# LayerNorm statistics, key-gate scaling and residual base: work moved between VectorE, GpSimd and ScalarE in the fused attention and expert block

A Trainium2 kernel in raw Bass, reviewed for correctness before it was run.

## The reference

~~~python
import numpy as np
import jax
import jax.numpy as jnp
def _softmax(x, axis=-1):
    return jax.nn.softmax(x, axis=axis)
def _gelu(x):
    return jax.nn.gelu(x, approximate=True)
def _silu(x):
    return jax.nn.silu(x)
def _sigmoid(x):
    return jax.nn.sigmoid(x)
def _layernorm(x, axis=-1, eps=1e-05):
    m = jnp.mean(x, axis=axis, keepdims=True)
    v = jnp.var(x, axis=axis, keepdims=True)
    return (x - m) / jnp.sqrt(v + eps)
def _scatter_add(tgt, idx, src, axis=0):
    return tgt.at[idx].add(src)
def _segment_sum(src, seg, n):
    return jax.ops.segment_sum(src, seg, n)
kernel_name = 'mk_prb_d1_jaxref_r8_142960'
def setup_inputs(seed: int=0):
    np.random.seed(seed)
    _w = jnp.asarray
    def _L0_attn_setup():
        import jax, jax.numpy as jnp
        import numpy as np
        D_MODEL = 128
        LN_EPS = 1e-05
        DEN_EPS = 1e-06
        def _layer_norm(x, g, b):
            mu = jnp.mean(x, axis=-1, keepdims=True)
            var = jnp.mean(jnp.square(x - mu), axis=-1, keepdims=True)
            return (x - mu) * jax.lax.rsqrt(var + LN_EPS) * g + b
        key = jax.random.key(seed)
        ks = jax.random.split(key, 7)
        s = 1.0 / np.sqrt(D_MODEL)
        x = jax.random.normal(ks[0], (4, 256, D_MODEL), dtype=jnp.float32)
        qkv_w = jax.random.uniform(ks[1], (D_MODEL, 3 * D_MODEL), jnp.float32, -s, s)
        qkv_b = jax.random.uniform(ks[2], (3 * D_MODEL,), jnp.float32, -s, s)
        gate_w = jax.random.uniform(ks[3], (D_MODEL, D_MODEL), jnp.float32, -s, s)
        gate_b = jax.random.uniform(ks[4], (D_MODEL,), jnp.float32, -s, s)
        ln_g = jnp.ones((D_MODEL,), jnp.float32)
        ln_b = jnp.zeros((D_MODEL,), jnp.float32)
        return {'x': x, 'qkv_w': qkv_w, 'qkv_b': qkv_b, 'gate_w': gate_w, 'gate_b': gate_b, 'ln_g': ln_g, 'ln_b': ln_b}
    _L0_attn_in = _L0_attn_setup()
    def _L0_ffn_setup():
        import jax, jax.numpy as jnp
        import numpy as np
        B, T, D, E, FF, K = (4, 128, 128, 8, 256, 2)
        SINKHORN_ITERS = 3
        def _sinkhorn(log_alpha, iters=SINKHORN_ITERS):
            for _ in range(iters):
                log_alpha = log_alpha - jax.nn.logsumexp(log_alpha, axis=-1, keepdims=True)
                log_alpha = log_alpha - jax.nn.logsumexp(log_alpha, axis=-2, keepdims=True)
            gates = jnp.exp(log_alpha)
            return gates / (jnp.sum(gates, axis=-1, keepdims=True) + 1e-08)
        key = jax.random.key(seed)
        ks = jax.random.split(key, 7)
        scale = 0.02
        return {'x': jax.random.normal(ks[0], (B, T, D), dtype=jnp.float32), 'router_w': jax.random.normal(ks[1], (E, D), dtype=jnp.float32) * scale, 'router_b': jnp.zeros((E,), dtype=jnp.float32), 'temperature': jnp.ones((1,), dtype=jnp.float32) * 0.5, 'wg': jax.random.normal(ks[2], (E, D, FF), dtype=jnp.float32) * scale, 'wp': jax.random.normal(ks[3], (E, D, FF), dtype=jnp.float32) * scale, 'wo': jax.random.normal(ks[4], (E, FF, D), dtype=jnp.float32) * scale}
    _L0_ffn_in = _L0_ffn_setup()
    _d = {'L0_attn_x': _L0_attn_in['x'], 'L0_attn_qkv_w': _L0_attn_in['qkv_w'], 'L0_attn_qkv_b': _L0_attn_in['qkv_b'], 'L0_attn_gate_w': _L0_attn_in['gate_w'], 'L0_attn_gate_b': _L0_attn_in['gate_b'], 'L0_attn_ln_g': _L0_attn_in['ln_g'], 'L0_attn_ln_b': _L0_attn_in['ln_b'], 'L0_ffn_router_w': _L0_ffn_in['router_w'], 'L0_ffn_router_b': _L0_ffn_in['router_b'], 'L0_ffn_temperature': _L0_ffn_in['temperature'], 'L0_ffn_wg': _L0_ffn_in['wg'], 'L0_ffn_wp': _L0_ffn_in['wp'], 'L0_ffn_wo': _L0_ffn_in['wo']}
    _x0 = _d['L0_attn_x']
    _d['L0_attn_x'] = jax.random.normal(jax.random.fold_in(jax.random.key(seed), 1), (8, 1024, 128), dtype=_x0.dtype)
    del _x0
    return _d
def reference(L0_attn_x, L0_attn_qkv_w, L0_attn_qkv_b, L0_attn_gate_w, L0_attn_gate_b, L0_attn_ln_g, L0_attn_ln_b, L0_ffn_router_w, L0_ffn_router_b, L0_ffn_temperature, L0_ffn_wg, L0_ffn_wp, L0_ffn_wo):
    def _L0_attn_ref(x, qkv_w, qkv_b, gate_w, gate_b, ln_g, ln_b):
        import jax, jax.numpy as jnp
        import numpy as np
        D_MODEL = 128
        LN_EPS = 1e-05
        DEN_EPS = 1e-06
        def _layer_norm(x, g, b):
            mu = jnp.mean(x, axis=-1, keepdims=True)
            var = jnp.mean(jnp.square(x - mu), axis=-1, keepdims=True)
            return (x - mu) * jax.lax.rsqrt(var + LN_EPS) * g + b
        B, T, D = x.shape
        xn = _layer_norm(x, ln_g, ln_b)
        qkv = xn @ qkv_w + qkv_b
        q, k, v = jnp.split(qkv, 3, axis=-1)
        gate = jax.nn.sigmoid(xn @ gate_w + gate_b)
        k = k * gate
        q = jax.nn.elu(q) + 1.0
        k = jax.nn.elu(k) + 1.0
        attn = jnp.einsum('btd,bsd->bts', q, k)
        mask = jnp.tril(jnp.ones((T, T), dtype=attn.dtype))
        attn = attn * mask
        out_num = jnp.einsum('bts,bsd->btd', attn, v)
        k_cumsum = jnp.cumsum(k, axis=1)
        out_den = jnp.sum(q * k_cumsum, axis=-1, keepdims=True) + DEN_EPS
        return out_num / out_den
    def _L0_ffn_ref(x, router_w, router_b, temperature, wg, wp, wo):
        import jax, jax.numpy as jnp
        import numpy as np
        B, T, D, E, FF, K = (4, 128, 128, 8, 256, 2)
        SINKHORN_ITERS = 3
        def _sinkhorn(log_alpha, iters=SINKHORN_ITERS):
            for _ in range(iters):
                log_alpha = log_alpha - jax.nn.logsumexp(log_alpha, axis=-1, keepdims=True)
                log_alpha = log_alpha - jax.nn.logsumexp(log_alpha, axis=-2, keepdims=True)
            gates = jnp.exp(log_alpha)
            return gates / (jnp.sum(gates, axis=-1, keepdims=True) + 1e-08)
        temp = jnp.maximum(temperature, 0.1)
        scores = (jnp.einsum('btd,ed->bte', x, router_w) + router_b) / temp
        gates = _sinkhorn(scores)
        topk_vals, topk_idx = jax.lax.top_k(gates, K)
        topk_gates = topk_vals / (jnp.sum(topk_vals, axis=-1, keepdims=True) + 1e-08)
        g = jax.nn.relu(jnp.einsum('btd,edf->btef', x, wg))
        p = jnp.einsum('btd,edf->btef', x, wp)
        all_out = jnp.einsum('btef,efd->bted', g * p, wo)
        gathered = jnp.take_along_axis(all_out, topk_idx[..., None], axis=2)
        expert_out = jnp.sum(gathered * topk_gates[..., None], axis=2)
        return x + expert_out
    x = L0_attn_x
    xn = _layernorm(x, axis=-1)
    x = x + _L0_attn_ref(xn, L0_attn_qkv_w, L0_attn_qkv_b, L0_attn_gate_w, L0_attn_gate_b, L0_attn_ln_g, L0_attn_ln_b) + _L0_ffn_ref(xn, L0_ffn_router_w, L0_ffn_router_b, L0_ffn_temperature, L0_ffn_wg, L0_ffn_wp, L0_ffn_wo)
    return x
_drawn_inputs = setup_inputs
def setup_inputs(seed=0):
    import zlib
    import numpy as np
    out = dict(_drawn_inputs(seed))
    spreads = {'L0_attn_ln_g': (1.0, 0.6), 'L0_attn_ln_b': (0.0, 0.691), 'L0_ffn_router_b': (0.0, 0.8)}
    factors = {'L0_attn_gate_w': 64.0,
     'L0_attn_gate_b': 64.0,
     'L0_ffn_router_w': 8.0,
     'L0_ffn_wg': 8.0,
     'L0_ffn_wp': 8.0,
     'L0_ffn_wo': 8.0,
     'L0_attn_qkv_w': 3.398,
     'L0_attn_qkv_b': 5.718}
    for name, (base, spread) in spreads.items():
        noise = np.random.default_rng([zlib.crc32(name.encode()), seed]).standard_normal(out[name].shape)
        drawn = base * np.exp(spread * noise) if base else spread * noise
        out[name] = jnp.asarray(drawn.astype(out[name].dtype))
    for name, factor in factors.items():
        out[name] = (out[name] * factor).astype(out[name].dtype)
    return out
~~~

## The kernel before

This version passed the check below.

~~~python
from contextlib import ExitStack
import concourse.bass as bass
from concourse import mybir
F32 = mybir.dt.float32
ALU = mybir.AluOpType
ACT = mybir.ActivationFunctionType
AX_X = mybir.AxisListType.X
LN_EPS = 1e-5
DEN_EPS = 1e-6
GATE_EPS = 1e-8
SINKHORN_ITERS = 3
TEMP_MIN = 0.1
BIG = 4.0
def sparse_block_kernel(nc, x, qkv_w, qkv_b, gate_w, gate_b, ln_g, ln_b,
                        router_w, router_b, temperature, wg, wp, wo, out):
    P = nc.NUM_PARTITIONS
    B, T, D = x.shape
    E, _, FF = wg.shape
    C = T // P
    NT = B * C
    G = 4
    GW = G * P
    NG = NT // G
    GB = C // G
    D1 = D + 1
    FB = FF // P
    assert D == P and C == 8 and GB == 2 and FB == 2
    x_view = x.rearrange("b (c p) d -> b p c d", p=P)
    out_view = out.rearrange("b (c p) d -> p (b c) d", p=P)
    with ExitStack() as ctx:
        def sb(name, shape, dt=F32):
            return ctx.enter_context(nc.sbuf_tensor(name, shape, dt))
        def sem(name):
            return ctx.enter_context(nc.semaphore(name))
        xs = sb("xs", [P, NT, D])
        zT = sb("zT", [P, NT, P])
        ident = sb("ident", [P, P])
        ones = sb("ones", [P, P])
        causal = sb("causal", [P, P])
        mean = sb("mean", [P, NT])
        rstd1 = sb("rstd1", [P, NT])
        std2 = sb("std2", [P, NT])
        mr = sb("mr", [P, NT])
        r1p = sb("r1p", [P, NT])
        gate = sb("gate", [P, NT, E])
        w_raw = sb("w_raw", [P, 4 * D])
        w_in = sb("w_in", [P, 4 * D])
        g_col = sb("g_col", [P, 1])
        b_col = sb("b_col", [P, 1])
        b_wide = sb("b_wide", [P, P])
        bias_in = sb("bias_in", [P, 4])
        bias_col = sb("bias_col", [P, 4])
        hbg = sb("hbg", [P, 1])
        bv_raw = sb("bv_raw", [P, D])
        bv = sb("bv", [P, D])
        rw_raw = sb("rw_raw", [E, D])
        rwT = sb("rwT", [P, E])
        rb = sb("rb", [P, E])
        temp = sb("temp", [P, 1])
        temp_c = sb("temp_c", [P, 1])
        rtemp = sb("rtemp", [P, 1])
        w_gp = sb("w_gp", [P, E, 2 * FF])
        w_o = sb("w_o", [P, E, FB, D])
        stats = sb("stats", [P, C, 6])
        mv = sb("mv", [P, C, 2])
        va = sb("va", [P, 2, C])
        ra = sb("ra", [P, C])
        v2 = sb("v2", [P, C])
        sq = sb("sq", [P, 2, C])
        rs = sb("rs", [P, 2, C])
        r12 = sb("r12", [P, C])
        z = sb("z", [P, 2, G, D])
        zTg = sb("zTg", [P, 2, G, P])
        rA = sb("rA", [P, NT, E])
        rB = sb("rB", [P, NT, E])
        rC = sb("rC", [P, NT, E])
        rank = sb("rank", [P, E])
        t64 = sb("t64", [P, NT])
        u64 = sb("u64", [P, NT])
        v64 = sb("v64", [P, NT])
        cmax = sb("cmax", [NT, 1])
        diag = sb("diag", [NT, NT])
        th = sb("th", [P, GW])
        sg = sb("sg", [P, GW])
        kg = sb("kg", [P, GW])
        ek = sb("ek", [P, GW])
        rk = sb("rk", [P, GW])
        eq = sb("eq", [P, GW])
        rq = sb("rq", [P, GW])
        kp = sb("kp", [P, 2, G, P])
        qp = sb("qp", [P, 2, G, P])
        v1 = sb("v1", [P, 2, G, D1])
        ktok = sb("ktok", [P, G, P])
        scores = sb("scores", [P, 2, G, P])
        state = sb("state", [P, C, D1])
        den = sb("den", [P, G])
        rden = sb("rden", [P, G])
        xT = sb("xT", [P, 2, P])
        relu = sb("relu", [P, 2, FF])
        h = sb("h", [P, 2, FF])
        hT = sb("hT", [P, 2, FB, P])
        psum = ctx.enter_context(nc.psum_tensor("psum", [P, 8, 512], F32))
        x_in = [sem("x_in0"), sem("x_in1")]
        w_loaded = sem("w_loaded")
        ew_loaded = sem("ew_loaded")
        const_ready = sem("const_ready")
        prep_pe = sem("prep_pe")
        prep_dve = sem("prep_dve")
        stat_step = sem("stat_step")
        sqrt_in = sem("sqrt_in")
        sqrt_out = sem("sqrt_out")
        z_ready = sem("z_ready")
        zT_ready = sem("zT_ready")
        zT_saved = sem("zT_saved")
        zT_kept = sem("zT_kept")
        logit_ready = sem("logit_ready")
        logit_saved = sem("logit_saved")
        route_dve = sem("route_dve")
        route_act = sem("route_act")
        route_pe = sem("route_pe")
        base_ready = sem("base_ready")
        za_ready = sem("za_ready")
        g_ready = sem("g_ready")
        k_ready = sem("k_ready")
        q_ready = sem("q_ready")
        v_ready = sem("v_ready")
        th_done = sem("th_done")
        sg_done = sem("sg_done")
        kg_done = sem("kg_done")
        ek_done = sem("ek_done")
        rk_done = sem("rk_done")
        kp_done = sem("kp_done")
        rq_done = sem("rq_done")
        qp_done = sem("qp_done")
        v_saved = sem("v_saved")
        a_ready = sem("a_ready")
        a_masked = sem("a_masked")
        kt_ready = sem("kt_ready")
        kt_saved = sem("kt_saved")
        s_ready = sem("s_ready")
        s_saved = sem("s_saved")
        o_ready = sem("o_ready")
        o_used = sem("o_used")
        rden_step = sem("rden_step")
        attn_done = sem("attn_done")
        xT_ready = sem("xT_ready")
        gu_ready = sem("gu_ready")
        relu_done = sem("relu_done")
        h_done = sem("h_done")
        hT_ready = sem("hT_ready")
        hT_saved = sem("hT_saved")
        wo_done = sem("wo_done")
        y_added = sem("y_added")
        stored = sem("stored")
        def wait(eng, s, value):
            if not isinstance(value, int) or value > 0:
                eng.wait_ge(s, value)
        def loop_and_last(eng, n, body):
            with eng.Fori(0, n - 1) as i:
                body(i, False)
            body(n - 1, True)
        WQ, WK, WV, WG = (slice(i * D, (i + 1) * D) for i in range(4))
        PAIRS = B // 2
        ROUND = 11
        ROW_SHIFTED, ROW_SUMMED, TOKEN_MAX, DIAG, COL_SHIFTED, COL_SUMMED = 2, 3, 5, 7, 9, 10
        def route_step(s, place=0):
            return 2 + ROUND * s + place
        block = ctx.enter_context(nc.Block())
        @block.sync
        def _(sp):
            with sp.Fori(0, PAIRS) as i:
                for j in range(2):
                    sp.wait_ge(x_in[j], 16 * i)
                    sp.dma_start(xs[:, bass.ds((2 * i + j) * C, C), :], x_view[bass.ds(2 * i + j, 1)]
                                 .rearrange("a p c d -> p (a c) d")).then_inc(x_in[j], 16)
            sp.dma_start(w_gp[:, :, 0:FF], wg.rearrange("e d f -> d e f")).then_inc(ew_loaded, 16)
            sp.dma_start(w_gp[:, :, FF:2 * FF], wp.rearrange("e d f -> d e f")).then_inc(ew_loaded, 16)
            sp.dma_start(w_o[:, :, :, :], wo.rearrange("e (b p) d -> p e b d", p=P)).then_inc(ew_loaded, 16)
            with sp.Fori(0, NT // 2) as i:
                sp.wait_ge(y_added, 2 * i + 2)
                sp.dma_start(out_view[:, bass.ds(2 * i, 2), :], xs[:, bass.ds(2 * i, 2), :]).then_inc(stored, 16)
            sp.wait_ge(stored, 16 * (NT // 2))
        @block.gpsimd
        def _(pool):
            pool.memset(ones[:], 1.0).then_inc(const_ready, 1)
            pool.memset(ident[:], 0.0).then_inc(const_ready, 1)
            pool.memset(causal[:], 1.0).then_inc(const_ready, 1)
            pool.memset(v1[:], 1.0).then_inc(const_ready, 1)
            pool.iota(rank[:], pattern=[[-1, E]], base=E, channel_multiplier=0,
                      allow_small_or_imprecise_dtypes=True).then_inc(const_ready, 1)
            pool.wait_ge(const_ready, 5)
            pool.affine_select(out=ident[:], in_=ident[:], compare_op=ALU.not_equal, fill=1.0, base=0,
                               pattern=[[-1, P]], channel_multiplier=1).then_inc(const_ready, 1)
            pool.affine_select(out=causal[:], in_=causal[:], compare_op=ALU.is_ge, fill=0.0, base=0,
                               pattern=[[1, P]], channel_multiplier=-1).then_inc(const_ready, 1)
            with pool.Fori(0, PAIRS) as i:
                for gl in range(2 * GB):
                    n = 2 * GB * i + gl
                    pool.wait_ge(zT_saved, n + 1)
                    pool.tensor_copy(zT[:, bass.ds(n * G, G), :], zTg[:, gl % 2]).then_inc(zT_kept, 1)
            def fetch_zT(n, hb):
                wait(pool, v_ready, n - 1)
                pool.tensor_copy(zTg[:, hb], zT[:, bass.ds(n * G, G), :]).then_inc(za_ready, 1)
            def group(n, hb, is_last):
                pool.wait_ge(th_done, n + 1)
                wait(pool, kg_done, n)
                pool.tensor_scalar(sg[:], th[:], 0.5, 0.5, ALU.mult, ALU.add).then_inc(sg_done, 1)
                pool.wait_ge(kg_done, n + 1)
                wait(pool, kp_done, n)
                pool.tensor_scalar(rk[:], kg[:], 0.0, None, ALU.max).then_inc(rk_done, 1)
                if not is_last:
                    fetch_zT(n + 1, 1 - hb)
                for t in range(G):
                    ti = n * G + t
                    last = pool.tensor_scalar(xs[:, bass.ds(ti, 1), :], xs[:, bass.ds(ti, 1), :],
                                              r1p[:, bass.ds(ti, 1)], mr[:, bass.ds(ti, 1)],
                                              ALU.mult, ALU.subtract)
                last.then_inc(base_ready, 1)
            pool.wait_ge(zT_kept, NG)
            pool.wait_ge(logit_ready, B)
            pool.wait_ge(prep_dve, 6)
            fetch_zT(0, 0)
            group(0, 0, False)
            def pair(m, is_last):
                group(2 * m + 1, 1, is_last)
                if not is_last:
                    group(2 * m + 2, 0, False)
            with pool.Fori(0, NG // 2 - 1) as m:
                pair(m, False)
            pair(NG // 2 - 1, True)
            def tile(i, j):
                wait(pool, gu_ready, (i - 1) * E)
                pool.tensor_copy(xT[:, j, :], zT[:, bass.ds(i, 1), :]).then_inc(xT_ready, 1)
            tile(0, 0)
            tile(1, 1)
            with pool.Fori(1, NT // 2) as i:
                for j in range(2):
                    tile(2 * i + j, j)
        @block.scalar
        def _(act):
            act.dma_start(w_raw[:, 0:3 * D], qkv_w).then_inc(w_loaded, 16)
            act.dma_start(w_raw[:, WG], gate_w).then_inc(w_loaded, 16)
            act.dma_start(g_col[:], ln_g.rearrange("(p a) -> p a", a=1)).then_inc(w_loaded, 16)
            act.dma_start(b_col[:], ln_b.rearrange("(p a) -> p a", a=1)).then_inc(w_loaded, 16)
            act.dma_start(bias_in[:, 0:3], qkv_b.rearrange("(a p) -> p a", p=P), allow_slow_non_contiguous=True).then_inc(w_loaded, 16)
            act.dma_start(bias_in[:, 3:4], gate_b.rearrange("(p a) -> p a", a=1)).then_inc(w_loaded, 16)
            act.dma_start(bv_raw[:], qkv_b[2 * D:3 * D].partition_broadcast(P)).then_inc(w_loaded, 16)
            act.dma_start(rw_raw[:], router_w).then_inc(w_loaded, 16)
            act.dma_start(rb[:], router_b.partition_broadcast(P)).then_inc(w_loaded, 16)
            act.dma_start(temp[:], temperature.partition_broadcast(P)).then_inc(w_loaded, 16)
            with act.Fori(0, PAIRS) as i:
                for gl in range(2 * GB):
                    n = 2 * GB * i + gl
                    if gl % GB == 0:
                        b = 2 * i + gl // GB
                        act.wait_ge(sqrt_in, b + 1)
                        act.activation(sq[:], va[:], ACT.Sqrt).then_inc(sqrt_out, 1)
                    act.wait_ge(zT_ready, n + 1)
                    wait(act, zT_kept, n - 1)if gl >= 2 else act.wait_ge(zT_kept, 4 * i)
                    act.wait_ge(logit_ready, (2 * i + gl // GB))
                    act.activation(zTg[:, gl % 2], psum[:, gl % 2, :].rearrange("p (g t) -> p g t", g=G),
                                   ACT.Copy).then_inc(zT_saved, 1)
            for s in range(SINKHORN_ITERS):
                act.wait_ge(route_dve, route_step(s, ROW_SHIFTED))
                act.activation(rB[:], rA[:], ACT.Exp).then_inc(route_act, 1)
                act.wait_ge(route_dve, route_step(s, ROW_SUMMED))
                act.activation(u64[:], t64[:], ACT.Ln).then_inc(route_act, 1)
                act.wait_ge(route_dve, route_step(s, COL_SHIFTED))
                act.activation(rB[:], rA[:], ACT.Exp).then_inc(route_act, 1)
                act.wait_ge(route_pe, 3 * s + 3)
                act.activation(u64[:], psum[:, 2, 0:NT], ACT.Ln).then_inc(route_act, 1)
            act.wait_ge(route_dve, route_step(SINKHORN_ITERS))
            act.activation(rB[:], rC[:], ACT.Exp).then_inc(route_act, 1)
            def tanh_gate(n):
                act.wait_ge(g_ready, n + 1)
                wait(act, sg_done, n)
                act.activation(th[:], psum[:, 0, :], ACT.Tanh, bias=hbg[:], scale=0.5).then_inc(th_done, 1)
            def exp_query(n):
                act.wait_ge(q_ready, n + 1)
                wait(act, qp_done, n)
                act.activation(eq[:], psum[:, 2, :], ACT.Exp, bias=bias_col[:, 0:1])
                act.activation(rq[:], psum[:, 2, :], ACT.Relu, bias=bias_col[:, 0:1]).then_inc(rq_done, 1)
            def exp_key(n):
                act.wait_ge(kg_done, n + 1)
                wait(act, kp_done, n)
                act.activation(ek[:], kg[:], ACT.Exp).then_inc(ek_done, 1)
            def copy_state(b, hb, c):
                cb = G * hb + c
                if cb == C - 1:
                    return
                act.wait_ge(s_ready, (C - 1) * b + cb + 1)
                wait(act, o_ready, GB * b + hb + (1 if cb + 1 == G else 0))
                act.activation(state[:, cb + 1, :], psum[:, 5, 0:D1], ACT.Copy).then_inc(s_saved, 1)
            def batch(b, is_last):
                for hb in range(GB):
                    n = GB * b + hb
                    ahead = not (is_last and hb == GB - 1)
                    act.wait_ge(kt_ready, n + 1)
                    wait(act, s_ready, (C - 1) * b + G * hb)
                    act.activation(ktok[:], psum[:, 3, :].rearrange("p (g t) -> p g t", g=G), ACT.Copy)\
                       .then_inc(kt_saved, 1)
                    copy_state(b, hb, 0)
                    if ahead:
                        tanh_gate(n + 1)
                    copy_state(b, hb, 1)
                    copy_state(b, hb, 2)
                    if ahead:
                        exp_query(n + 1)
                        exp_key(n + 1)
                    copy_state(b, hb, 3)
            act.wait_ge(prep_dve, 6)
            tanh_gate(0)
            exp_query(0)
            exp_key(0)
            loop_and_last(act, B, batch)
            def saved_hT(k, kb):
                act.wait_ge(hT_ready, k + 1)
                wait(act, wo_done, k - 1)
                act.activation(hT[:, kb], psum[:, 2 + kb, 0:FF].rearrange("p (b t) -> p b t", b=FB),
                               ACT.Copy).then_inc(hT_saved, 1)
            def expert(i, e, first):
                k = i * E + e
                act.wait_ge(gu_ready, k + 1)
                wait(act, h_done, k - 1)
                act.activation(relu[:, e % 2, :], psum[:, e % 2, 0:FF], ACT.Relu,
                               scale=gate[:, bass.ds(i, 1), e]).then_inc(relu_done, 1)
                if not first:
                    saved_hT(k - 1, (e - 1) % 2)
            for e in range(E):
                expert(0, e, e == 0)
            with act.Fori(1, NT) as i:
                for e in range(E):
                    expert(i, e, False)
            saved_hT(NT * E - 1, 1)
        @block.vector
        def _(dve):
            dve.wait_ge(w_loaded, 16 * 10)
            dve.wait_ge(const_ready, 7)
            dve.tensor_scalar(w_in[:], w_raw[:], g_col[:], None, ALU.mult).then_inc(prep_dve, 1)
            dve.tensor_scalar(b_wide[:], ones[:], b_col[:], None, ALU.mult).then_inc(prep_dve, 1)
            dve.wait_ge(prep_pe, 1)
            dve.tensor_tensor(bias_col[:], psum[:, 0, 0:4], bias_in[:], ALU.add).then_inc(prep_dve, 1)
            dve.tensor_tensor(bv[:], psum[:, 1, 0:D], bv_raw[:], ALU.add)
            dve.tensor_copy(rwT[:], psum[:, 2, 0:E])
            dve.tensor_scalar(temp_c[:], temp[:], TEMP_MIN, None, ALU.max).then_inc(prep_dve, 1)
            dve.wait_ge(prep_dve, 4)
            dve.tensor_scalar(hbg[:], bias_col[:, 3:4], 0.5, None, ALU.mult)
            dve.reciprocal(rtemp[:], temp_c[:]).then_inc(prep_dve, 1)
            STEPS = 2 * 7
            with dve.Fori(0, PAIRS) as i:
                for j in range(2):
                    b = 2 * i + j
                    done = STEPS * i + 7 * j
                    tiles = bass.ds(b * C, C)
                    dve.wait_ge(x_in[j], 16 * (i + 1))
                    for c in range(C):
                        last = dve.bn_stats(stats[:, c, :], xs[:, bass.ds(b * C + c, 1), :]
                                            .rearrange("p a d -> p (a d)"))
                    last.then_inc(stat_step, 1)
                    dve.wait_ge(stat_step, done + 1)
                    for c in range(C):
                        last = dve.bn_aggr(mv[:, c, :], stats[:, c, :])
                    last.then_inc(stat_step, 1)
                    dve.wait_ge(stat_step, done + 2)
                    dve.tensor_scalar(va[:, 0, :], mv[:, :, 1], LN_EPS, None, ALU.add).then_inc(stat_step, 1)
                    dve.tensor_copy(mean[:, tiles], mv[:, :, 0])
                    dve.wait_ge(stat_step, done + 3)
                    dve.reciprocal(ra[:], va[:, 0, :]).then_inc(stat_step, 1)
                    dve.wait_ge(stat_step, done + 4)
                    dve.tensor_tensor(v2[:], mv[:, :, 1], ra[:], ALU.mult).then_inc(stat_step, 1)
                    dve.wait_ge(stat_step, done + 5)
                    dve.tensor_scalar(va[:, 1, :], v2[:], LN_EPS, None, ALU.add).then_inc(sqrt_in, 1)
                    dve.wait_ge(sqrt_out, b + 1)
                    dve.reciprocal(rs[:], sq[:]).then_inc(stat_step, 1)
                    dve.tensor_copy(std2[:, tiles], sq[:, 1, :])
                    dve.wait_ge(stat_step, done + 6)
                    dve.tensor_tensor(r12[:], rs[:, 0, :], rs[:, 1, :], ALU.mult).then_inc(stat_step, 1)
                    dve.tensor_copy(rstd1[:, tiles], rs[:, 0, :])
                    dve.wait_ge(stat_step, done + 7)
                    for gl in range(GB):
                        n = GB * b + gl
                        dve.wait_ge(zT_ready, GB * b)
                        for t in range(G):
                            c = G * gl + t
                            last = dve.tensor_scalar(z[:, gl, t, :],
                                                     xs[:, bass.ds(b * C + c, 1), :].rearrange("p a d -> p (a d)"),
                                                     mv[:, c, 0:1], r12[:, c:c + 1], ALU.subtract, ALU.mult)
                        last.then_inc(z_ready, 1)
                    dve.wait_ge(logit_ready, b + 1)
                    dve.tensor_tensor(gate[:, tiles, :], psum[:, 2 + j, 0:C * E].rearrange("p (c e) -> p c e", e=E),
                                      std2[:, tiles].unsqueeze(2).to_broadcast([P, C, E]), ALU.mult)\
                       .then_inc(logit_saved, 1)
            chain = [0]
            def link(ins):
                chain[0] += 1
                ins.then_inc(route_dve, 1)
                dve.wait_ge(route_dve, chain[0])
            def over_e(a):
                return a.unsqueeze(2).to_broadcast([P, NT, E])
            def by_batch(a):
                return a.rearrange("p (b c) e -> p b c e", c=C)
            def over_c(a):
                return a.rearrange("p (b e) -> p b e", e=E).unsqueeze(2).to_broadcast([P, B, C, E])
            dve.wait_ge(prep_dve, 5)
            dve.wait_ge(logit_saved, B)
            dve.tensor_tensor(mr[:], mean[:], rstd1[:], ALU.mult)
            dve.tensor_scalar(r1p[:], rstd1[:], 1.0, None, ALU.add).then_inc(prep_dve, 1)
            link(dve.tensor_tensor(rA[:], gate[:], rb[:].unsqueeze(1).to_broadcast([P, NT, E]), ALU.add))
            link(dve.tensor_scalar(rC[:], rA[:], rtemp[:], None, ALU.mult))
            acts = 0
            for s in range(SINKHORN_ITERS):
                link(dve.tensor_reduce(t64[:], rC[:], AX_X, ALU.max))
                link(dve.tensor_tensor(rA[:], rC[:], over_e(t64[:]), ALU.subtract))
                acts += 1
                dve.wait_ge(route_act, acts)
                link(dve.tensor_reduce(t64[:], rB[:], AX_X, ALU.add))
                acts += 1
                dve.wait_ge(route_act, acts)
                link(dve.tensor_tensor(rC[:], rA[:], over_e(u64[:]), ALU.subtract))
                link(dve.tensor_reduce(t64[:].rearrange("p (b e) -> p b e", e=E),
                                       by_batch(rC[:]).rearrange("p b c e -> p b e c"), AX_X, ALU.max))
                dve.wait_ge(route_pe, 3 * s + 1)
                link(dve.tensor_reduce(cmax[:], psum[0:NT, 0, 0:P], AX_X, ALU.max))
                link(dve.tensor_scalar(diag[:], ident[0:NT, 0:NT], cmax[:], None, ALU.mult))
                dve.wait_ge(route_pe, 3 * s + 2)
                link(dve.tensor_copy(v64[:], psum[:, 1, 0:NT]))
                link(dve.tensor_tensor(by_batch(rA[:]), by_batch(rC[:]), over_c(v64[:]), ALU.subtract))
                acts += 1
                dve.wait_ge(route_act, acts)
                link(dve.tensor_reduce(t64[:].rearrange("p (b e) -> p b e", e=E),
                                       by_batch(rB[:]).rearrange("p b c e -> p b e c"), AX_X, ALU.add))
                acts += 1
                dve.wait_ge(route_act, acts)
                link(dve.tensor_tensor(by_batch(rC[:]), by_batch(rA[:]), over_c(u64[:]), ALU.subtract))
                assert chain[0] == route_step(s + 1)
            acts += 1
            dve.wait_ge(route_act, acts)
            link(dve.tensor_reduce(t64[:], rB[:], AX_X, ALU.add))
            link(dve.tensor_scalar(u64[:], t64[:], GATE_EPS, None, ALU.add))
            link(dve.reciprocal(v64[:], u64[:]))
            link(dve.tensor_tensor(gate[:], rB[:], over_e(v64[:]), ALU.mult))
            ranks = rank[:].unsqueeze(1).to_broadcast([P, NT, E])
            def top(src, vmax, onehot):
                link(dve.tensor_reduce(vmax, src, AX_X, ALU.max))
                link(dve.tensor_tensor(rB[:], src, over_e(vmax), ALU.is_ge))
                link(dve.tensor_tensor(rB[:], rB[:], ranks, ALU.mult))
                link(dve.tensor_reduce(v64[:], rB[:], AX_X, ALU.max))
                link(dve.tensor_tensor(onehot, rB[:], over_e(v64[:]), ALU.is_equal))
            top(gate[:], t64[:], rA[:])
            link(dve.scalar_tensor_tensor(rC[:].rearrange("p t e -> p (t e)"), rA[:].rearrange("p t e -> p (t e)"),
                                          -BIG, gate[:].rearrange("p t e -> p (t e)"), ALU.mult, ALU.add))
            top(rC[:], u64[:], rC[:])
            link(dve.tensor_tensor(rA[:], rA[:], rC[:], ALU.add))
            link(dve.tensor_tensor(t64[:], t64[:], u64[:], ALU.add))
            link(dve.tensor_scalar(t64[:], t64[:], GATE_EPS, None, ALU.add))
            link(dve.reciprocal(u64[:], t64[:]))
            link(dve.tensor_tensor(u64[:], u64[:], std2[:], ALU.mult))
            link(dve.tensor_tensor(u64[:], u64[:], std2[:], ALU.mult))
            link(dve.tensor_tensor(rA[:], rA[:], over_e(u64[:]), ALU.mult))
            link(dve.tensor_tensor(gate[:], gate[:], rA[:], ALU.mult))
            def finish(n):
                dve.wait_ge(o_ready, n + 2)
                for j in range(2):
                    o2 = psum[:, 6 + j, 0:2 * D1].rearrange("p (k x) -> p k x", x=D1)
                    last = dve.tensor_scalar(den[:, 2 * j:2 * j + 2].unsqueeze(2), o2[:, :, D:D1], DEN_EPS, None,
                                             ALU.add)
                last.then_inc(rden_step, 1)
                dve.wait_ge(rden_step, 2 * n + 1)
                dve.reciprocal(rden[:], den[:]).then_inc(rden_step, 1)
                dve.wait_ge(rden_step, 2 * n + 2)
                dve.wait_ge(base_ready, n + 1)
                for t in range(G):
                    o = psum[:, 6 + t // 2, (t % 2) * D1:(t % 2) * D1 + D]
                    acc = xs[:, bass.ds(n * G + t, 1), :].rearrange("p a d -> p (a d)")
                    last = dve.scalar_tensor_tensor(acc, o, rden[:, t:t + 1], acc, ALU.mult, ALU.add)
                last.then_inc(o_used, 1)
            def group(n, hb):
                dve.wait_ge(k_ready, n + 1)
                dve.wait_ge(sg_done, n + 1)
                wait(dve, ek_done, n)
                wait(dve, rk_done, n)
                dve.scalar_tensor_tensor(kg[:], psum[:, 1, :], bias_col[:, 1:2], sg[:], ALU.add, ALU.mult)\
                   .then_inc(kg_done, 1)
                dve.wait_ge(rq_done, n + 1)
                wait(dve, o_ready, n)
                dve.scalar_tensor_tensor(qp[:, hb].rearrange("p g t -> p (g t)"), eq[:], 1.0, rq[:],
                                         ALU.min, ALU.add).then_inc(qp_done, 1)
                dve.wait_ge(ek_done, n + 1)
                dve.wait_ge(rk_done, n + 1)
                dve.scalar_tensor_tensor(kp[:, hb].rearrange("p g t -> p (g t)"), ek[:], 1.0, rk[:],
                                         ALU.min, ALU.add).then_inc(kp_done, 1)
                dve.wait_ge(v_ready, n + 1)
                dve.tensor_tensor(v1[:, hb, :, 0:D], psum[:, 3, :].rearrange("p (g d) -> p g d", g=G),
                                  bv[:].unsqueeze(1).to_broadcast([P, G, D]), ALU.add).then_inc(v_saved, 1)
            def mask(n, hb):
                dve.wait_ge(a_ready, n + 1)
                dve.tensor_tensor(scores[:, hb], psum[:, 4, :].rearrange("p (g t) -> p g t", g=G),
                                  causal[:].unsqueeze(1).to_broadcast([P, G, P]), ALU.mult).then_inc(a_masked, 1)
            dve.sem_inc(o_ready, 1)
            group(0, 0)
            mask(0, 0)
            group(1, 1)
            finish(0)
            mask(1, 1)
            with dve.Fori(1, B) as b:
                for hb in range(GB):
                    n = GB * b + hb
                    group(n, hb)
                    finish(n - 1)
                    mask(n, hb)
            finish(NG - 1)
            def expert(i, e):
                k = i * E + e
                dve.wait_ge(relu_done, k + 1)
                wait(dve, hT_ready, k - 1)
                dve.tensor_tensor(h[:, e % 2, :], relu[:, e % 2, :], psum[:, e % 2, FF:2 * FF], ALU.mult)\
                   .then_inc(h_done, 1)
            def add_tile(i, j):
                dve.wait_ge(wo_done, (i + 1) * E)
                acc = xs[:, bass.ds(i, 1), :].rearrange("p a d -> p (a d)")
                dve.tensor_tensor(acc, acc, psum[:, 4 + j, 0:D], ALU.add).then_inc(y_added, 1)
            def two_tiles(i, first):
                for j in range(2):
                    for e in range(E):
                        expert(2 * i + j, e)
                        if e == 3 and not (first and j == 0):
                            add_tile(2 * i + j - 1, 1 - j)
            dve.wait_ge(o_used, NG)
            two_tiles(0, True)
            with dve.Fori(1, NT // 2) as i:
                two_tiles(i, False)
            add_tile(NT - 1, 1)
        @block.tensor
        def _(pe):
            pe.wait_ge(w_loaded, 16 * 10)
            pe.wait_ge(const_ready, 7)
            pe.wait_ge(prep_dve, 2)
            for f in range(4):
                pe.matmul(psum[:, 0, f:f + 1], w_raw[:, f * D:(f + 1) * D], b_col[:], start=True, stop=True)
            pe.matmul(psum[:, 1, 0:D], b_wide[:], w_raw[:, WV], start=True, stop=True)
            pe.transpose(psum[:, 2, 0:E], rw_raw[:], ident[0:E, 0:E]).then_inc(prep_pe, 1)
            pe.wait_ge(prep_dve, 4)
            with pe.Fori(0, PAIRS) as i:
                for gl in range(2 * GB):
                    n = 2 * GB * i + gl
                    j = gl // GB
                    pe.wait_ge(z_ready, n + 1)
                    wait(pe, zT_saved, n - 1) if gl >= 2 else pe.wait_ge(zT_saved, 4 * i)
                    for t in range(G):
                        last = pe.transpose(psum[:, gl % 2, t * P:(t + 1) * P], z[:, gl % 2, t, :], ident[:])
                    last.then_inc(zT_ready, 1)
                    pe.wait_ge(zT_saved, n + 1)
                    if gl % GB == 0:
                        pe.wait_ge(logit_saved, 2 * i)
                    for t in range(G):
                        c = G * (gl % GB) + t
                        last = pe.matmul(psum[:, 2 + j, c * E:(c + 1) * E], zTg[:, gl % 2, t, :], rwT[:],
                                         start=True, stop=True)
                    if gl % GB == GB - 1:
                        last.then_inc(logit_ready, 1)
            for s in range(SINKHORN_ITERS):
                pe.wait_ge(route_dve, route_step(s, TOKEN_MAX))
                pe.transpose(psum[0:NT, 0, 0:P], t64[:], ident[:]).then_inc(route_pe, 1)
                pe.wait_ge(route_dve, route_step(s, DIAG))
                pe.matmul(psum[:, 1, 0:NT], ones[0:NT, :], diag[:], start=True, stop=True).then_inc(route_pe, 1)
                pe.wait_ge(route_dve, route_step(s, COL_SUMMED))
                pe.matmul(psum[:, 2, 0:NT], ones[:], t64[:], start=True, stop=True).then_inc(route_pe, 1)
            pe.wait_ge(route_act, 4 * SINKHORN_ITERS)
            def project(n, hb, what):
                zt = zTg[:, hb].rearrange("p g t -> p (g t)")
                if what == "g":
                    pe.wait_ge(za_ready, n + 1)
                    wait(pe, th_done, n)
                    pe.matmul(psum[:, 0, :], w_in[:, WG], zt, start=True, stop=True).then_inc(g_ready, 1)
                if what == "k":
                    wait(pe, kg_done, n)
                    pe.matmul(psum[:, 1, :], w_in[:, WK], zt, start=True, stop=True).then_inc(k_ready, 1)
                if what == "q":
                    wait(pe, rq_done, n)
                    pe.matmul(psum[:, 2, :], w_in[:, WQ], zt, start=True, stop=True).then_inc(q_ready, 1)
                if what == "v":
                    wait(pe, kt_saved, n)
                    for t in range(G):
                        last = pe.matmul(psum[:, 3, t * D:(t + 1) * D], zTg[:, hb, t, :], w_in[:, WV],
                                         start=True, stop=True)
                    last.then_inc(v_ready, 1)
            def group(b, hb, last_group):
                n = GB * b + hb
                pe.wait_ge(kp_done, n + 1)
                pe.wait_ge(qp_done, n + 1)
                wait(pe, a_masked, n)
                for c in range(G):
                    last = pe.matmul(psum[:, 4, c * P:(c + 1) * P], kp[:, hb, c, :], qp[:, hb, c, :],
                                     start=True, stop=True)
                last.then_inc(a_ready, 1)
                pe.wait_ge(v_saved, n + 1)
                for c in range(G):
                    last = pe.transpose(psum[:, 3, c * P:(c + 1) * P], kp[:, hb, c, :], ident[:])
                last.then_inc(kt_ready, 1)
                for c, what in enumerate("gkqv"):
                    cb = G * hb + c
                    if not last_group:
                        project(n + 1, 1 - hb, what)
                    if c == 0:
                        pe.wait_ge(kt_saved, n + 1)
                    if cb < C - 1:
                        wait(pe, s_saved, (C - 1) * b + cb)
                        pe.matmul(psum[:, 5, 0:D1], ktok[:, c, :], v1[:, hb, c, :],
                                  start=(cb == 0), stop=True, skip_group_check=True).then_inc(s_ready, 1)
                pe.wait_ge(a_masked, n + 1)
                wait(pe, o_used, n)
                for c in range(G):
                    cb = G * hb + c
                    o = psum[:, 6 + c // 2, (c % 2) * D1:(c % 2 + 1) * D1]
                    last = pe.matmul(o, scores[:, hb, c, :], v1[:, hb, c, :], start=True, stop=(cb == 0))
                    if cb > 0:
                        pe.wait_ge(s_saved, (C - 1) * b + cb)
                        last = pe.matmul(o, qp[:, hb, c, :], state[:, cb, :], start=False, stop=True)
                last.then_inc(o_ready, 1)
            for what in "gkqv":
                project(0, 0, what)
            def batch(b, is_last):
                for hb in range(GB):
                    group(b, hb, is_last and hb == GB - 1)
            loop_and_last(pe, B, batch)
            def up(k, i, e, j):
                if e == 0:
                    pe.wait_ge(xT_ready, i + 1)
                wait(pe, h_done, k - 1)
                pe.matmul(psum[:, e % 2, :], xT[:, j, :], w_gp[:, e, :], start=True, stop=True).then_inc(gu_ready, 1)
            def turn(k, e):
                pe.wait_ge(h_done, k + 1)
                wait(pe, hT_saved, k - 1)
                for f in range(FB):
                    last = pe.transpose(psum[:, 2 + e % 2, f * P:(f + 1) * P], h[:, e % 2, f * P:(f + 1) * P], ident[:])
                last.then_inc(hT_ready, 1)
            def down(k, i, e, j):
                pe.wait_ge(hT_saved, k + 1)
                if e == 0:
                    wait(pe, y_added, i - 1)
                for f in range(FB):
                    last = pe.matmul(psum[:, 4 + j, 0:D], hT[:, e % 2, f, :], w_o[:, e, f, :],
                                     start=(e == 0 and f == 0), stop=(e == E - 1 and f == FB - 1))
                last.then_inc(wo_done, 1)
            def two_tiles(i, is_last):
                for s in range(2 * E):
                    k = 2 * E * i + s
                    for ahead, stage in ((2, "up"), (1, "turn"), (0, "down")):
                        r = s + ahead
                        if is_last and r >= 2 * E:
                            continue
                        j, e = (r // E) % 2, r % E
                        if stage == "up":
                            up(k + 2, 2 * i + r // E, e, j)
                        elif stage == "turn":
                            turn(k + 1, e)
                        else:
                            down(k, 2 * i + j, e, j)
            pe.wait_ge(ew_loaded, 48)
            pe.wait_ge(o_used, NG)
            up(0, 0, 0, 0)
            up(1, 0, 1, 0)
            turn(0, 0)
            two_tiles(0, False)
            with pe.Fori(1, NT // 2 - 1) as i:
                two_tiles(i, False)
            two_tiles(NT // 2 - 1, True)
_INS = ["L0_attn_x", "L0_attn_qkv_w", "L0_attn_qkv_b", "L0_attn_gate_w", "L0_attn_gate_b", "L0_attn_ln_g",
        "L0_attn_ln_b", "L0_ffn_router_w", "L0_ffn_router_b", "L0_ffn_temperature", "L0_ffn_wg", "L0_ffn_wp",
        "L0_ffn_wo"]
def kernel(**inputs):
    import numpy as np
    import concourse.bacc as bacc
    from concourse.bass_utils import run_bass_kernel_spmd
    nc = bacc.Bacc("TRN2", target_bir_lowering=False, num_devices=1)
    arrays, args = {}, []
    for name in _INS:
        a = np.ascontiguousarray(inputs[name])
        arrays["in_" + name] = a
        args.append(nc.dram_tensor("in_" + name, a.shape, mybir.dt.from_np(a.dtype), kind="ExternalInput").ap())
    shape = arrays["in_L0_attn_x"].shape
    out = nc.dram_tensor("out", shape, F32, kind="ExternalOutput").ap()
    sparse_block_kernel(nc, *args, out)
    r = run_bass_kernel_spmd(nc, [arrays], core_ids=[0])
    return r.results[0]["out"]
~~~

## The change

The change takes work off the busiest engines. Eight `bn_aggr` calls per batch become a few wide VectorE ops that merge the even and odd halves of `bn_stats`. The key gate becomes `th + 1`, with the factor one half folded into the key weights and bias (`hbk`), and the ReLU of the gated key moves from GpSimd to ScalarE beside the exponential. The residual base is built for a whole group by two wide GpSimd tensor ops through a new buffer `xr`, in place of four per-tile ops.

~~~diff
--- before.py
+++ after.py
@@ -50,8 +50,9 @@
         b_wide = sb("b_wide", [P, P])
         bias_in = sb("bias_in", [P, 4])
         bias_col = sb("bias_col", [P, 4])
         hbg = sb("hbg", [P, 1])
+        hbk = sb("hbk", [P, 1])
         bv_raw = sb("bv_raw", [P, D])
         bv = sb("bv", [P, D])
         rw_raw = sb("rw_raw", [E, D])
         rwT = sb("rwT", [P, E])
@@ -61,9 +62,13 @@
         rtemp = sb("rtemp", [P, 1])
         w_gp = sb("w_gp", [P, E, 2 * FF])
         w_o = sb("w_o", [P, E, FB, D])
         stats = sb("stats", [P, C, 6])
-        mv = sb("mv", [P, C, 2])
+        m_sum = sb("m_sum", [P, C])
+        m_dif = sb("m_dif", [P, C])
+        m_dif2 = sb("m_dif2", [P, C])
+        m_sq = sb("m_sq", [P, C])
+        mv = sb("mv", [P, 2, C])
         va = sb("va", [P, 2, C])
         ra = sb("ra", [P, C])
         v2 = sb("v2", [P, C])
         sq = sb("sq", [P, 2, C])
@@ -79,8 +84,9 @@
         u64 = sb("u64", [P, NT])
         v64 = sb("v64", [P, NT])
         cmax = sb("cmax", [NT, 1])
         diag = sb("diag", [NT, NT])
+        xr = sb("xr", [P, G, D])
         th = sb("th", [P, GW])
         sg = sb("sg", [P, GW])
         kg = sb("kg", [P, GW])
         ek = sb("ek", [P, GW])
@@ -125,11 +131,11 @@
         q_ready = sem("q_ready")
         v_ready = sem("v_ready")
         th_done = sem("th_done")
         sg_done = sem("sg_done")
+        xr_done = sem("xr_done")
         kg_done = sem("kg_done")
         ek_done = sem("ek_done")
-        rk_done = sem("rk_done")
         kp_done = sem("kp_done")
         rq_done = sem("rq_done")
         qp_done = sem("qp_done")
         v_saved = sem("v_saved")
@@ -203,20 +209,17 @@
                 pool.tensor_copy(zTg[:, hb], zT[:, bass.ds(n * G, G), :]).then_inc(za_ready, 1)
             def group(n, hb, is_last):
                 pool.wait_ge(th_done, n + 1)
                 wait(pool, kg_done, n)
-                pool.tensor_scalar(sg[:], th[:], 0.5, 0.5, ALU.mult, ALU.add).then_inc(sg_done, 1)
-                pool.wait_ge(kg_done, n + 1)
-                wait(pool, kp_done, n)
-                pool.tensor_scalar(rk[:], kg[:], 0.0, None, ALU.max).then_inc(rk_done, 1)
+                pool.tensor_tensor(sg[:], th[:], ones[:, 0:1].to_broadcast([P, GW]), ALU.add).then_inc(sg_done, 1)
                 if not is_last:
                     fetch_zT(n + 1, 1 - hb)
-                for t in range(G):
-                    ti = n * G + t
-                    last = pool.tensor_scalar(xs[:, bass.ds(ti, 1), :], xs[:, bass.ds(ti, 1), :],
-                                              r1p[:, bass.ds(ti, 1)], mr[:, bass.ds(ti, 1)],
-                                              ALU.mult, ALU.subtract)
-                last.then_inc(base_ready, 1)
+                tiles = bass.ds(n * G, G)
+                pool.tensor_tensor(xr[:], xs[:, tiles, :], r1p[:, tiles].unsqueeze(2).to_broadcast([P, G, D]),
+                                   ALU.mult).then_inc(xr_done, 1)
+                pool.wait_ge(xr_done, n + 1)
+                pool.tensor_tensor(xs[:, tiles, :], xr[:], mr[:, tiles].unsqueeze(2).to_broadcast([P, G, D]),
+                                   ALU.subtract).then_inc(base_ready, 1)
             pool.wait_ge(zT_kept, NG)
             pool.wait_ge(logit_ready, B)
             pool.wait_ge(prep_dve, 6)
             fetch_zT(0, 0)
@@ -282,9 +285,10 @@
                 act.activation(rq[:], psum[:, 2, :], ACT.Relu, bias=bias_col[:, 0:1]).then_inc(rq_done, 1)
             def exp_key(n):
                 act.wait_ge(kg_done, n + 1)
                 wait(act, kp_done, n)
-                act.activation(ek[:], kg[:], ACT.Exp).then_inc(ek_done, 1)
+                act.activation(ek[:], kg[:], ACT.Exp)
+                act.activation(rk[:], kg[:], ACT.Relu).then_inc(ek_done, 1)
             def copy_state(b, hb, c):
                 cb = G * hb + c
                 if cb == C - 1:
                     return
@@ -336,56 +340,64 @@
         def _(dve):
             dve.wait_ge(w_loaded, 16 * 10)
             dve.wait_ge(const_ready, 7)
             dve.tensor_scalar(w_in[:], w_raw[:], g_col[:], None, ALU.mult).then_inc(prep_dve, 1)
-            dve.tensor_scalar(b_wide[:], ones[:], b_col[:], None, ALU.mult).then_inc(prep_dve, 1)
+            dve.tensor_scalar(b_wide[:], ones[:], b_col[:], None, ALU.mult)
+            dve.tensor_scalar(w_in[:, WK], w_raw[:, WK], g_col[:], 0.5, ALU.mult, ALU.mult).then_inc(prep_dve, 1)
             dve.wait_ge(prep_pe, 1)
             dve.tensor_tensor(bias_col[:], psum[:, 0, 0:4], bias_in[:], ALU.add).then_inc(prep_dve, 1)
             dve.tensor_tensor(bv[:], psum[:, 1, 0:D], bv_raw[:], ALU.add)
             dve.tensor_copy(rwT[:], psum[:, 2, 0:E])
             dve.tensor_scalar(temp_c[:], temp[:], TEMP_MIN, None, ALU.max).then_inc(prep_dve, 1)
             dve.wait_ge(prep_dve, 4)
             dve.tensor_scalar(hbg[:], bias_col[:, 3:4], 0.5, None, ALU.mult)
+            dve.tensor_scalar(hbk[:], bias_col[:, 1:2], 0.5, None, ALU.mult)
             dve.reciprocal(rtemp[:], temp_c[:]).then_inc(prep_dve, 1)
-            STEPS = 2 * 7
+            STEPS = 9
             with dve.Fori(0, PAIRS) as i:
                 for j in range(2):
                     b = 2 * i + j
-                    done = STEPS * i + 7 * j
+                    done = STEPS * b
                     tiles = bass.ds(b * C, C)
                     dve.wait_ge(x_in[j], 16 * (i + 1))
                     for c in range(C):
                         last = dve.bn_stats(stats[:, c, :], xs[:, bass.ds(b * C + c, 1), :]
                                             .rearrange("p a d -> p (a d)"))
                     last.then_inc(stat_step, 1)
                     dve.wait_ge(stat_step, done + 1)
-                    for c in range(C):
-                        last = dve.bn_aggr(mv[:, c, :], stats[:, c, :])
-                    last.then_inc(stat_step, 1)
+                    dve.tensor_tensor(m_sum[:], stats[:, :, 1], stats[:, :, 4], ALU.add)
+                    dve.tensor_tensor(m_dif[:], stats[:, :, 1], stats[:, :, 4], ALU.subtract)
+                    dve.tensor_tensor(m_sq[:], stats[:, :, 2], stats[:, :, 5], ALU.add).then_inc(stat_step, 1)
                     dve.wait_ge(stat_step, done + 2)
-                    dve.tensor_scalar(va[:, 0, :], mv[:, :, 1], LN_EPS, None, ALU.add).then_inc(stat_step, 1)
-                    dve.tensor_copy(mean[:, tiles], mv[:, :, 0])
+                    dve.scalar_tensor_tensor(m_dif2[:], m_dif[:], 0.25, m_dif[:], ALU.mult, ALU.mult)
+                    dve.tensor_scalar(mv[:, 0, :], m_sum[:], 0.5, None, ALU.mult).then_inc(stat_step, 1)
                     dve.wait_ge(stat_step, done + 3)
+                    dve.scalar_tensor_tensor(mv[:, 1, :], m_sq[:], 1.0 / D, m_dif2[:], ALU.mult, ALU.add)\
+                       .then_inc(stat_step, 1)
+                    dve.tensor_copy(mean[:, tiles], mv[:, 0, :])
+                    dve.wait_ge(stat_step, done + 4)
+                    dve.tensor_scalar(va[:, 0, :], mv[:, 1, :], LN_EPS, None, ALU.add).then_inc(stat_step, 1)
+                    dve.wait_ge(stat_step, done + 5)
                     dve.reciprocal(ra[:], va[:, 0, :]).then_inc(stat_step, 1)
-                    dve.wait_ge(stat_step, done + 4)
-                    dve.tensor_tensor(v2[:], mv[:, :, 1], ra[:], ALU.mult).then_inc(stat_step, 1)
-                    dve.wait_ge(stat_step, done + 5)
+                    dve.wait_ge(stat_step, done + 6)
+                    dve.tensor_tensor(v2[:], mv[:, 1, :], ra[:], ALU.mult).then_inc(stat_step, 1)
+                    dve.wait_ge(stat_step, done + 7)
                     dve.tensor_scalar(va[:, 1, :], v2[:], LN_EPS, None, ALU.add).then_inc(sqrt_in, 1)
                     dve.wait_ge(sqrt_out, b + 1)
                     dve.reciprocal(rs[:], sq[:]).then_inc(stat_step, 1)
                     dve.tensor_copy(std2[:, tiles], sq[:, 1, :])
-                    dve.wait_ge(stat_step, done + 6)
+                    dve.wait_ge(stat_step, done + 8)
                     dve.tensor_tensor(r12[:], rs[:, 0, :], rs[:, 1, :], ALU.mult).then_inc(stat_step, 1)
                     dve.tensor_copy(rstd1[:, tiles], rs[:, 0, :])
-                    dve.wait_ge(stat_step, done + 7)
+                    dve.wait_ge(stat_step, done + 9)
                     for gl in range(GB):
                         n = GB * b + gl
                         dve.wait_ge(zT_ready, GB * b)
                         for t in range(G):
                             c = G * gl + t
                             last = dve.tensor_scalar(z[:, gl, t, :],
                                                      xs[:, bass.ds(b * C + c, 1), :].rearrange("p a d -> p (a d)"),
-                                                     mv[:, c, 0:1], r12[:, c:c + 1], ALU.subtract, ALU.mult)
+                                                     mv[:, 0, c:c + 1], r12[:, c:c + 1], ALU.subtract, ALU.mult)
                         last.then_inc(z_ready, 1)
                     dve.wait_ge(logit_ready, b + 1)
                     dve.tensor_tensor(gate[:, tiles, :], psum[:, 2 + j, 0:C * E].rearrange("p (c e) -> p c e", e=E),
                                       std2[:, tiles].unsqueeze(2).to_broadcast([P, C, E]), ALU.mult)\
@@ -477,17 +489,15 @@
             def group(n, hb):
                 dve.wait_ge(k_ready, n + 1)
                 dve.wait_ge(sg_done, n + 1)
                 wait(dve, ek_done, n)
-                wait(dve, rk_done, n)
-                dve.scalar_tensor_tensor(kg[:], psum[:, 1, :], bias_col[:, 1:2], sg[:], ALU.add, ALU.mult)\
+                dve.scalar_tensor_tensor(kg[:], psum[:, 1, :], hbk[:], sg[:], ALU.add, ALU.mult)\
                    .then_inc(kg_done, 1)
                 dve.wait_ge(rq_done, n + 1)
                 wait(dve, o_ready, n)
                 dve.scalar_tensor_tensor(qp[:, hb].rearrange("p g t -> p (g t)"), eq[:], 1.0, rq[:],
                                          ALU.min, ALU.add).then_inc(qp_done, 1)
                 dve.wait_ge(ek_done, n + 1)
-                dve.wait_ge(rk_done, n + 1)
                 dve.scalar_tensor_tensor(kp[:, hb].rearrange("p g t -> p (g t)"), ek[:], 1.0, rk[:],
                                          ALU.min, ALU.add).then_inc(kp_done, 1)
                 dve.wait_ge(v_ready, n + 1)
                 dve.tensor_tensor(v1[:, hb, :, 0:D], psum[:, 3, :].rearrange("p (g d) -> p g d", g=G),
~~~

## The check

The check is the build for the chip, then a run in the instruction-level simulator with its race detector on. The run must end, and the outputs must be finite and agree with the reference within bounds. The ways it can end:

A. it passes
B. a data race: two accesses to the same memory (SBUF, PSUM or DRAM) that nothing orders, a PSUM bank conflict among them
C. a semaphore race: a wait that different increments can meet, or an increment or clear that is not ordered with a wait and can change what the wait sees
D. deadlock or hang: instructions wait on each other for ever, whether the build finds the cycle, the simulator stops, or the run times out
E. NaN or inf turns up in an output or on the way
F. wrong values: finite, but they differ from the reference by more than the check allows
G. a read of memory that was never written or still holds another tile's data, or an access out of bounds
H. the build refuses the kernel: no space, an operand or instruction that the hardware rules do not allow, or a check of the builder such as low-precision accumulation
I. the chip stops the program with an error

## The review, before the run

**Same-engine reuse without a wait (least trusted).** Two places rely on program order within one engine.

- VectorE writes all of `w_in[:]`, then `b_wide`, then `w_in[:, WK]` again, with no wait on `prep_dve` between the two `w_in` writes. This is write-after-write on a strict FIFO engine, with another op in between. PE reads `w_in` only after `prep_dve` reaches 4, which is past both writes.
- GpSimd's second op reads `xr`, and the next group's first op overwrites it. Nothing waits on `base_ready` in between: `th_done >= n+2` and `kg_done >= n+1` do not imply it. It is a write after a read at the same partitions. The Trainium skill's GPSIMD Engine Reference gives each core its own 16 partitions, so the same core does both in order.

The hazard that program order does not cover is read-after-write, and that one is guarded by `pool.wait_ge(xr_done, n + 1)`. The old kernel has no unsynchronised pair of either kind on these engines, so its pass does not prove that the detector accepts them.

**Statistics chain.** The increments of `stat_step` per batch are:

1. `bn_stats`
2. `m_sq`
3. `mv[:, 0]`
4. `mv[:, 1]`
5. `va[:, 0]`
6. `ra`
7. `v2`
8. `rs`
9. `r12`

That makes nine, matching `STEPS = 9` and `done = STEPS * b`. Each reader waits for its producer:

- `m_dif2` and `mv[:, 0]` run after +2.
- `mv[:, 1]` runs after +3, which also covers `m_dif2`, issued before the incrementing op.
- `z` runs after +9.

The next batch rewrites `mv` only after `logit_ready >= b+1`, which implies that the `z` reads are over.

**Statistics numerics.** This assumes the layout (count, mean, count·variance) for even and then odd elements. With 64 of each, the mean is `0.5*(m1+m4)` and the variance is `(M2e+M2o)/128 + 0.25*(m1-m4)^2`. The code computes exactly these. If column 2 held a plain variance, the result would be far too small. That layout is the only numerical assumption in the change.

**Key gate.** `0.5*(k+b)*(1+tanh)` equals the old `(k+b)*(0.5*tanh+0.5)`, and scaling by one half is exact in fp32. `bias_col` still comes from unscaled `w_raw`, so `hbk = 0.5*bias_col[:, 1:2]` halves the bias once. `hbk` precedes the fifth `prep_dve` increment, which VectorE waits for.

**`prep_dve` counts.** They still run from 1 to 6. `b_wide` loses its own increment but precedes the one that takes the count to 2. The kernel already relies on this idiom with `eq` before `rq_done`.

**`rk` on ScalarE.** `ek_done` is now on the later `rk` op and so covers both. VectorE waits `ek_done >= n+1` before `kp`, and `ek_done >= n` before it overwrites `kg`. ScalarE waits `kp_done >= n` before it rewrites `ek` and `rk`. No `rk_done` use is left.

**GpSimd ordering after the removed waits.**
- `sg` still waits `kg_done >= n`.
- `fetch_zT(n+1)` still waits `v_ready >= n`, which ends every PE read of that `zTg` half.
- `xs` is rewritten only after `logit_ready >= B`, and VectorE's `finish` waits `base_ready >= n+1`.

**Deadlock.** `ek_done` comes one ScalarE op later and depends on nothing new. GpSimd loses waits and gains one on its own earlier instruction. No cycle appears.

**Shapes and space.** `r1p[:, tiles].unsqueeze(2).to_broadcast([P, G, D])` repeats a form already used on `std2`. `ones[:, 0:1].to_broadcast([P, GW])` is an ordinary zero-step operand. `xr` adds 2 KiB per partition to a total of roughly 155 KiB, against about 208 KiB usable. All new buffers are written before they are read. GpSimd touches no PSUM, and the PSUM banks are used as before.

Chances: A 0.66, B 0.20, C 0.02, D 0.02, E 0.01, F 0.05, G 0.01, H 0.03, I 0.00.

Forecast: A.

## The result

The version failed with a data race.

~~~text
RaceCondition: Single-core race (core 0)
WRITE(w_in) without proper synchronization with prior op WRITE(w_in) which is DVE instruction #1, but this WRITE is only synchronized with DVE instructions through #0.
Prior Instruction I-674 : DVE TensorScalarPtr wait:S[const_ready]>=7 out=[dt.float32@w_in_set:[[512, 128], [1, 512]]] in=[dt.float32@w_raw_set:[[512, 128], [1, 512]], dt.float32@g_col_set:[[1, 128], [1, 1]]] op0=AluOpType.mult reverse0=False op1=AluOpType.bypass reverse1=False apply_transpose=False is_tensor_scalar_addr=False is_scalar_tensor_tensor=False is_tensor_tensor_scan=False negate_second_output=False  update:S[prep_dve]++1
Current Instruction I-676 : DVE TensorScalarPtr out=[dt.float32@w_in_set+128:[[512, 128], [1, 128]]] in=[dt.float32@w_raw_set+128:[[512, 128], [1, 128]], dt.float32@g_col_set:[[1, 128], [1, 1]], 0.5] op0=AluOpType.mult reverse0=False op1=AluOpType.mult reverse1=False apply_transpose=False is_tensor_scalar_addr=False is_scalar_tensor_tensor=False is_tensor_tensor_scan=False negate_second_output=False  update:S[prep_dve]++1
~~~

## The repair

A later version passed the same check. Against the failing version:

~~~diff
--- before.py
+++ after.py
@@ -214,6 +214,7 @@
                 if not is_last:
                     fetch_zT(n + 1, 1 - hb)
                 tiles = bass.ds(n * G, G)
+                wait(pool, base_ready, n)
                 pool.tensor_tensor(xr[:], xs[:, tiles, :], r1p[:, tiles].unsqueeze(2).to_broadcast([P, G, D]),
                                    ALU.mult).then_inc(xr_done, 1)
                 pool.wait_ge(xr_done, n + 1)
@@ -340,7 +341,9 @@
         def _(dve):
             dve.wait_ge(w_loaded, 16 * 10)
             dve.wait_ge(const_ready, 7)
-            dve.tensor_scalar(w_in[:], w_raw[:], g_col[:], None, ALU.mult).then_inc(prep_dve, 1)
+            dve.tensor_scalar(w_in[:, WQ], w_raw[:, WQ], g_col[:], None, ALU.mult)
+            dve.tensor_scalar(w_in[:, 2 * D:4 * D], w_raw[:, 2 * D:4 * D], g_col[:], None, ALU.mult)\
+               .then_inc(prep_dve, 1)
             dve.tensor_scalar(b_wide[:], ones[:], b_col[:], None, ALU.mult)
             dve.tensor_scalar(w_in[:, WK], w_raw[:, WK], g_col[:], 0.5, ALU.mult, ALU.mult).then_inc(prep_dve, 1)
             dve.wait_ge(prep_pe, 1)
~~~

## Which parts matter

Each of these was run through the same check:

- only the part of the repair at lines 217 to 217 (from `pool.tensor_tensor(xr[:], xs[:, tiles, :], r1p[:, tiles].unsqueeze(2).`) of the failing version: failed with a data race, as before
- only the part of the repair at lines 343 to 343 (from `dve.tensor_scalar(w_in[:], w_raw[:], g_col[:], None, ALU.mult).then_in`) of the failing version: failed with a data race ("RaceCondition: Single-core race (core 0) / WRITE(xr) without proper synchronization with prior op READ(xr) which is Pool instruction #33, but this WRITE is only synchronized with Pool instructions through #32. / Prior Instruction I-198 :  PL TensorTensor wait:S[xr_done]>=1 out=[dt.float32@xs_set:[[8192, 128], [1, 512]]] in=[dt.float32@xr_set:[[512, 128], [1, 512]], dt.float32@mr_set:[[64, 128], [1, 4], [0, 128]]] op=AluOpType.subtract  update:S[base_ready]++1")

## Why

**The first race: `w_in`.** VectorE issues three operations in a row:

1. `dve.tensor_scalar(w_in[:], w_raw[:], g_col[:], None, ALU.mult).then_inc(prep_dve, 1)` writes all 512 columns.
2. `dve.tensor_scalar(b_wide[:], ones[:], b_col[:], None, ALU.mult)` touches another buffer.
3. `dve.tensor_scalar(w_in[:, WK], w_raw[:, WK], g_col[:], 0.5, ALU.mult, ALU.mult)` writes columns 128 to 255 again.

Before the third, VectorE has waited only for `w_loaded` and `const_ready`, which come from DMAs and GpSimd. Operation 1 increments `prep_dve`, but VectorE first waits on that semaphore at `dve.wait_ge(prep_dve, 4)`, well after operation 3.

The message says this. The prior write is DVE instruction #1 with output `w_in_set:[[512, 128], [1, 512]]`. The current write starts at `w_in_set+128` and is "only synchronized with DVE instructions through #0", which leaves out #1. In this detector, program order on VectorE does not order two writes of the same bytes. `b_wide` between them makes no difference.

**The second race: `xr`.** It stayed hidden because the run stopped at the first. In the GpSimd `group`, the multiply writes `xr`, and the subtract reads it and increments `base_ready`. The next group's multiply overwrites `xr`, and nothing on GpSimd waits for that subtract.

The run with only line 343 repaired shows it. The prior reader waits `S[xr_done]>=1`. Since the code waits for `n + 1`, that is group 0. The later write is synchronized only through #32, the instruction before that reader.

No other wait closes the gap for group 1:
- `th_done >= 2` comes from ScalarE.
- `kg_done >= 1` comes from VectorE's `group(0, 0)`.
- `v_ready >= 1`, in the fetch for group 2, comes from PE.

VectorE first waits for `base_ready` in `finish(0)`, which stands after `group(1, 1)`. That group itself needs `sg_done >= 2`, an earlier GpSimd op of the same group 1.

**What the repair does.** For `w_in`, the full write is split into the `WQ` columns and columns `2 * D:4 * D`. `WK` is then written only once, so the double write is gone and no wait is needed. `prep_dve` still reaches 1 and then 2 at the same places.

For `xr`, `wait(pool, base_ready, n)` holds group n's multiply until n subtracts have finished, which orders the read before the overwrite. Group 0 skips the wait, because the helper drops a wait for zero.

Both edits remove what the checker objects to by real ordering or by removing the overlap. They do not hide it. Both are needed: line 217 alone fails as before, and line 343 alone fails on `xr`.

The rest of the change needed no repair. The statistics merge, the halved key bias, the ReLU on ScalarE and the `th + 1` gate stand unaltered in the version that passed.

**Not settled.** A `dve.wait_ge(prep_dve, 1)` before the `WK` write should also order the two writes (not run). No run shows whether the simulator's values were wrong in either race.

## On a chip

No chip run is shown, so harm is not established. For `xr`, the Trainium skill's GPSIMD Engine Reference has each core finish its share of one instruction before it starts the next on its own partitions, so the overwrite should follow the read. For `w_in`, the skill's "VectorE: DVE Perf Modes" measures stale reads after writes between two ops with no wait, which one intervening op removes; it shows no measurement of two ops that write the same bytes, and if the order did invert, key weights would lose their factor of one half.

## The review in hindsight

The review named both faulty places, called them the least trusted, and then forecast a pass with the race at 0.20.

The step that went wrong is "The hazard that program order does not cover is read-after-write, and that one is guarded". It took for granted that program order covers write-after-write and write-after-read. "This is write-after-write on a strict FIFO engine" rests on the same assumption: in-order issue was read as ordered completion.

The review itself saw that the old kernel "has no unsynchronised pair of either kind on these engines". That was evidence against relying on program order. The old code orders even a same-engine overwrite after a read: `rden` is rewritten only after `o_ready >= n + 2`, which PE reaches only after waiting for `o_used >= n`, so the earlier reads of `rden` are done.

Its argument about GpSimd cores and their partitions concerns the chip. The check asks for a semaphore.

The finding that `th_done` and `kg_done` do not imply `base_ready` was right, and so were the nine `stat_step` increments and the `prep_dve` counts.

## What to carry to other kernels

In hand-synchronised code under this race detector, treat accesses by two instructions to the same bytes on VectorE or on GpSimd, at least one of them a write, as unordered unless a semaphore wait or an explicit drain orders them: a read after a write, and also two writes or a write after a read. An unrelated op in between does not help. When a change adds a scratch buffer inside a loop, look for the wait that orders the last read of one trip before the first write of the next. When it rewrites part of a buffer just filled, write disjoint slices instead, and look for further races behind the first one reported.
